# A change to a kernel

A Trainium2 kernel in raw Bass. Each change is traced through the code before it is run; then its result is given, and at the end why.

## The inputs

The reference program's inputs, by name, type and shape:

~~~text
r_dense_t: float32 [512, 256]
ids: int32 [512, 26]
tbl_0: float32 [1000, 64]
tbl_1: float32 [125000, 64]
tbl_2: float32 [1000, 64]
tbl_3: float32 [12500, 64]
tbl_4: float32 [12500, 64]
tbl_5: float32 [12500, 64]
tbl_6: float32 [1000, 64]
tbl_7: float32 [12500, 64]
tbl_8: float32 [1000, 64]
tbl_9: float32 [1250, 64]
tbl_10: float32 [125000, 64]
tbl_11: float32 [1250, 64]
tbl_12: float32 [1250, 64]
tbl_13: float32 [1000, 64]
tbl_14: float32 [1000, 64]
tbl_15: float32 [1250, 64]
tbl_16: float32 [1000, 64]
tbl_17: float32 [1250, 64]
tbl_18: float32 [125000, 64]
tbl_19: float32 [1000, 64]
tbl_20: float32 [1250, 64]
tbl_21: float32 [1000, 64]
tbl_22: float32 [12500, 64]
tbl_23: float32 [1000, 64]
tbl_24: float32 [1000, 64]
tbl_25: float32 [1000, 64]
W_top1: float32 [768, 512]
b_top1: float32 [512]
W_top2: float32 [512, 256]
b_top2: float32 [256]
W_top3: float32 [256, 1]
L0_rec_Wd: float32 [128, 256]
L0_rec_gd: float32 [128]
L0_rec_bd: float32 [128]
L0_rec_Ws: float32 [128, 64]
L0_rec_gs: float32 [128]
L0_rec_bs: float32 [128]
L0_rec_Wsi: float32 [32, 26]
L0_rec_gsi: float32 [32]
L0_rec_bsi: float32 [32]
L0_rec_Wl: float32 [512, 528]
L0_rec_gl: float32 [512]
L0_rec_bl: float32 [512]
~~~

## The kernel

This version passes the check below. Parts that the changes do not touch are left out, as marked.

~~~python
from contextlib import ExitStack
import numpy as np
import concourse.bass as bass
from concourse import mybir
ALU = mybir.AluOpType
ACT = mybir.ActivationFunctionType
AX = mybir.AxisListType
F32 = mybir.dt.float32
I32 = mybir.dt.int32
P = 128
VOCAB = [1000, 125000, 1000, 12500, 12500, 12500, 1000, 12500, 1000, 1250, 125000, 1250, 1250, 1000,
         1000, 1250, 1000, 1250, 125000, 1000, 1250, 1000, 12500, 1000, 1000, 1000]
NF = len(VOCAB)
D = 64
EW = 128
PR = 32
B = 512
CHUNKS = B // P
HALF = P // 2
TILES = HALF * NF // P
QUARTERS = 4
QB = HALF // QUARTERS
SLOTS = CHUNKS * QUARTERS
SPAN = 6
MAXD = 512
USED = 384
DENSE = 256
H1 = 512
H2 = 256
BANDS = 4
BAND = PR // BANDS
MOMENTS = PR + 2
KU = USED // P
KD = DENSE // P
EPS = 1e-5
def pair_pieces():
    pieces, at = [], 0
# ... lines 38 to 45 left out
PIECES = pair_pieces()
KZ = PIECES[-1][0] + 1
MOVES = 16 * (len(PIECES) + 1)
LAST_BY_SP = [piece for piece in PIECES if piece[0] % 2 == 0]
LAST_BY_ACT = [piece for piece in PIECES if piece[0] % 2 == 1]
def first_sample(t):
    return P * t // NF
def tiles_of(q):
    end = [-(-(q1 + 1) * QB * NF // P) for q1 in range(QUARTERS)]
    begin = end[q - 1] if q else 0
    return begin, end[q] - begin
def mix_parts(q):
    parts = []
    for t in range(TILES):
        lo = max(q * QB, first_sample(t))
        hi = min((q + 1) * QB, (P * (t + 1) - 1) // NF + 1)
        if lo < hi:
            parts.append((t, lo - first_sample(t), lo - q * QB, hi - lo))
    return parts
PACK = {}
# ... lines 66 to 69 left out
PACKED = max(end for _, end in PACK.values())
PAIR_PACK = {}
# ... lines 72 to 75 left out
PAIR_COLUMNS = max(end for _, end in PAIR_PACK.values())
def tower(nc, table, ids, offs, small, row_w, owner, dense_t, wd_t, pairs, wl, w1, w2, z_dram, s_dram, out):
    with ExitStack() as ctx:
        def sb(name, shape, dt=F32):
            return ctx.enter_context(nc.sbuf_tensor(name, shape, dt))
        def psum(name, shape):
            return ctx.enter_context(nc.psum_tensor(name, shape, F32))
        def sem(name):
            return ctx.enter_context(nc.semaphore(name))
        turn_ps = psum("turn_ps", [P, 512])
        quad_ps = psum("quad_ps", [P, 512])
        mix_ps = psum("mix_ps", [P, 512])
        dots_ps = psum("dots_ps", [P, 512])
        proj_ps = psum("proj_ps", [P, 2, 512])
        o_ps = psum("o_ps", [P, 512])
        o_turn_ps = psum("o_turn_ps", [P, 512])
        dense_ps = [o_ps[:], o_turn_ps[:], o_ps[:], o_turn_ps[:]]
        x_ps = dots_ps
        xsum_ps = dots_ps
        moment_ps = o_ps[0:MOMENTS, :]
        h1_ps = [quad_ps[:], mix_ps[:], turn_ps[:], proj_ps[:, 0, :]]
        h2_ps = [dots_ps[:], proj_ps[:, 1, :]]
        h2_last_ps = o_turn_ps
        y_ps = o_ps[:, 0:CHUNKS]
        ids_sb = sb("ids_sb", [P, CHUNKS * TILES * 2], I32)
        offs_sb = sb("offs_sb", [P, CHUNKS * TILES * 2], I32)
        rows_sb = sb("rows_sb", [P, CHUNKS * TILES * 2], I32)
        e_rows = sb("e_rows", [P, CHUNKS, TILES, 2 * D])
        e_unit = sb("e_unit", [P, TILES, 2 * D])
        e_cols = sb("e_cols", [P, 2, 4 * P])
        e_prod = sb("e_prod", [P, 4 * 2, D])
        var_n = sb("var_n", [P, 8])
        std_n = sb("std_n", [P, 8])
# ... lines 109 to 122 left out
        eye_sb, ws_sb, wsi_sb, gs_sb, gd_sb, bd_sb, gl_sb, bl_sb, b1_sb, b2_sb, w3_sb = (
            small_sb[:, begin:end] for begin, end in PACK.values())
# ... lines 125 to 159 left out
        w1_sb = sb("w1_sb", [P, KU + KD, H1])
        w2_sb = sb("w2_sb", [P, H1 // P, H2])
        o_sq = sb("o_sq", [P, MAXD])
        o_var = sb("o_var", [P, 1])
        o_std = sb("o_std", [P, 1])
        o_rstd = sb("o_rstd", [P, 1])
        o_unit = sb("o_unit", [P, USED])
        o_sb = sb("o_sb", [P, KU, B])
        h1_dense = sb("h1_dense", [P, H1 // P, B])
        h1_sb = sb("h1_sb", [P, H1 // P, B])
        h2_sb = sb("h2_sb", [P, H2 // P, B])
        y_out = sb("y_out", [P, CHUNKS])
        ids_in, small_in, mixw_in, dense_in = sem("ids_in"), sem("small_in"), sem("mixw_in"), sem("dense_in")
        w1_in, wl_in, w2_in, out_done = sem("w1_in"), sem("wl_in"), sem("w2_in"), sem("out_done")
        pairs_in, w1_dense_in = sem("pairs_in"), sem("w1_dense_in")
        gathered = [[sem(f"gathered{chunk}_{q}") for q in range(QUARTERS)] for chunk in range(CHUNKS)]
        rows_ready = sem("rows_ready")
        consts = sem("consts")
        prep_dve, prep_pe, prep_act = sem("prep_dve"), sem("prep_pe"), sem("prep_act")
        turned, cols_ready, quad_done, var_ready, std_ready, unit_ready = (
            sem(n) for n in ("turned", "cols_ready", "quad_done", "var_ready", "std_ready", "unit_ready"))
        mixed, f_ready, projected, sq_ready, ssq_ready, stdp_ready = (
            sem(n) for n in ("mixed", "f_ready", "projected", "sq_ready", "ssq_ready", "stdp_ready"))
        y_ready, x_placed, dotted, z_saved, z_moved = (
# ... lines 184 to 188 left out
        xsum_done, xsum_saved, pick_ready, moment_done, moment_saved, moment_ready = (
            sem(n) for n in ("xsum_done", "xsum_saved", "pick_ready", "moment_done", "moment_saved", "moment_ready"))
        o_done, osq_done, ostd_done, orstd_done, o_scaled, o_turned, o_saved, x_ready, moments_ready = (
            sem(n) for n in ("o_done", "osq_done", "ostd_done", "orstd_done", "o_scaled", "o_turned",
                             "o_saved", "x_ready", "moments_ready"))
        wl_summed, z_out = sem("wl_summed"), sem("z_out")
        dense_done, dense_saved, wl_mean_ready, wl_ready, h1_summed, o_saved_dve = (
            sem(n) for n in ("dense_done", "dense_saved", "wl_mean_ready", "wl_ready", "h1_summed", "o_saved_dve"))
        h1_done, h1_ready, h2_done, h2_ready, top_done, y_done = (
            sem(n) for n in ("h1_done", "h1_ready", "h2_done", "h2_ready", "top_done", "y_done"))
        block = ctx.enter_context(nc.Block())
        def place(s):
            return s // QUARTERS, s % QUARTERS
        def wait(eng, semaphore, count):
            if not isinstance(count, int) or count > 0:
                eng.wait_ge(semaphore, count)
        def is_last(chunk):
            return isinstance(chunk, int) and chunk == CHUNKS - 1
        def o_turned_to(chunk, j):
            if is_last(chunk) and j == KU - 1:
                return h1_ps[H1 // P - 1][:, 0:P]
            return o_turn_ps[:, P * j:P * (j + 1)]
        def read_piece(eng, chunk, pairs_on_rows, piece, semaphore):
            t, row, band, pair, number = piece
            eng.dma_start(pairs_on_rows[row:row + number, t, :, :],
                          z_dram[chunk, band, :, :].rearrange("(k p) (c g) -> (p c) k g", k=4, g=PR)[pair:pair + number, :, :]
                          ).then_inc(semaphore, 16)
        def read_moments(eng, chunk, semaphore):
            eng.dma_start(moments[0:PR, chunk, :, :], s_dram[chunk, :, :].rearrange("(k p) g -> p k g", k=4)
                          ).then_inc(semaphore, 16)
        @block.sync
        def _(sp):
            sp.dma_start(ids_sb[:], ids).then_inc(ids_in, 16)
            sp.dma_start(offs_sb[:], offs).then_inc(ids_in, 16)
            sp.dma_start(small_sb[:], small).then_inc(small_in, 16)
            sp.dma_start(wd_sb[:], wd_t).then_inc(dense_in, 16)
            sp.dma_start(dense_sb[:], dense_t).then_inc(dense_in, 16)
            sp.dma_start(w1_sb[:, KU:KU + KD, :], w1[:, KU:KU + KD, :]).then_inc(w1_dense_in, 16)
            sp.dma_start(row_w_sb[:], row_w).then_inc(mixw_in, 16)
            sp.dma_start(owner_sb[:], owner).then_inc(mixw_in, 16)
            sp.dma_start(pairs_sb[:], pairs).then_inc(pairs_in, 16)
            for q in range(3):
                sp.wait_ge(gathered[0][q], 32 * tiles_of(q)[1])
                begin, end = q * KZ // 3, (q + 1) * KZ // 3
                sp.dma_start(wl_sb[:, begin:end, :], wl[:, begin:end, :]).then_inc(wl_in, 16)
            sp.wait_ge(gathered[0][3], 32 * tiles_of(3)[1])
            sp.dma_start(w1_sb[:, 0:KU, :], w1[:, 0:KU, :]).then_inc(w1_in, 16)
            sp.dma_start(w2_sb[:], w2).then_inc(w2_in, 16)
            def write_z(chunk):
                sp.wait_ge(z_saved, chunk * QUARTERS + QUARTERS)
                mine = z_mine[:, bass.ds(chunk, 1), :, :]
                sp.dma_start(z_dram[bass.ds(chunk, 1), :, :, :].rearrange("s b p n -> p (s b) n"),
                             mine[:, :, 1:PR + 1, :].rearrange("p s (b c) g -> p (s b) (c g)", b=BANDS)).then_inc(z_out, 16)
                sp.dma_start(s_dram[bass.ds(chunk, 1), :, :].rearrange("s p g -> p (s g)"),
                             mine[:, :, 0, :].rearrange("p s g -> p (s g)")).then_inc(z_out, 16)
                sp.wait_ge(z_out, chunk * 32 + 32)
            def read_z(chunk):
                for piece in PIECES:
                    read_piece(sp, chunk, z_pairs, piece, z_moved)
                read_moments(sp, chunk, z_moved)
            write_z(0)
            read_z(0)
            for chunk in range(1, CHUNKS - 1):
                write_z(chunk)
                sp.wait_ge(o_done, chunk)
                sp.wait_ge(moments_ready, chunk)
                read_z(chunk)
            last = CHUNKS - 1
            sp.wait_ge(z_saved, SLOTS)
            sp.dma_start(z_dram[last, :, :, :].rearrange("b p n -> p b n"),
                         z_mine[:, last, 1:PR + 1, :].rearrange("p (b c) g -> p b (c g)", b=BANDS)).then_inc(z_last_out, 16)
            sp.wait_ge(z_last_out, 16)
            for piece in LAST_BY_SP:
                read_piece(sp, last, z_last, piece, z_last_in[piece[0]])
            sp.wait_ge(s_last_out, 16)
            read_moments(sp, last, s_last_in)
            sp.wait_ge(y_done, 1)
            sp.dma_start(out, y_out[:]).then_inc(out_done, 16)
            sp.wait_ge(out_done, 16)
        @block.gpsimd
        def _(pool):
            pool.memset(ones[:], 1.0).then_inc(consts, 1)
            pool.memset(eps[:], EPS).then_inc(consts, 1)
            pool.memset(gram[:], 0.0).then_inc(consts, 1)
            pool.memset(proj_w[:], 0.0).then_inc(consts, 1)
            pool.memset(feats[:, :, :, 0], 1.0).then_inc(consts, 1)
            pool.wait_ge(rows_ready, 1)
            def after_round(i):
                if i >= 1:
                    pool.wait_ge(dotted, i)
                elif i == 0:
                    pool.wait_ge(mixed, 1)
            for chunk in range(CHUNKS):
                for q in range(QUARTERS):
                    after_round(chunk * QUARTERS + q - 2)
                    t0, nt = tiles_of(q)
                    for t in range(t0, t0 + nt):
                        for ab in range(2):
                            col = (chunk * TILES + t) * 2 + ab
                            pool.indirect_dma_start(
                                out=e_rows[:, chunk, t, D * ab:D * (ab + 1)], out_offset=None, in_=table,
                                in_offset=bass.IndirectOffsetOnAxis(ap=rows_sb[:, col:col + 1], axis=0),
                            ).then_inc(gathered[chunk][q], 16)
        @block.tensor
        def _(pe):
# ... lines 294 to 296 left out
            pe.matmul(quad_ps[:, 0:PR], ones[0:NF, :], wsi_c[:], start=True, stop=True).then_inc(prep_pe, 1)
            pe.transpose(turn_ps[:, 0:D], ws_c[:], eye_sb[0:D, 0:D]).then_inc(prep_pe, 1)
            pe.wait_ge(prep_act, 2)
            pe.matmul(mix_ps[:, 0:D], ws_rows[:].rearrange("p a d -> p (a d)"), ws_rows[:, 0, :], start=True,
                      stop=True).then_inc(prep_pe, 1)
            pe.wait_ge(prep_act, 3)
            pe.transpose(o_turn_ps[0:D, 0:EW], ws_grows[:], eye_sb).then_inc(prep_pe, 1)
            pe.wait_ge(dense_in, 32)
            pe.wait_ge(prep_dve, 3)
            for j in range(KD):
                mm = pe.matmul(x_ps[:], wd_c[:, j, :], dense_sb[:, j, :], start=(j == 0), stop=(j == KD - 1))
            mm.then_inc(prep_pe, 1)
            def top_dense(j):
                if j >= 2:
                    pe.wait_ge(dense_saved, j - 1)
                for c in range(KD):
                    mm = pe.matmul(dense_ps[j], w1_sb[:, KU + c, P * j:P * (j + 1)], dense_sb[:, c, :],
                                   start=(c == 0), stop=(c == KD - 1))
                mm.then_inc(dense_done, 1)
            pe.wait_ge(w1_dense_in, 16)
            top_dense(0)
            pe.wait_ge(prep_act, 6)
            pe.matmul(proj_ps[:, 1, :], ones[:], x_sq[:], start=True, stop=True).then_inc(prep_pe, 1)
            def sum_x():
                pe.wait_ge(x_ready, 1)
                pe.matmul(xsum_ps[:], ones[:], x_sb[:], start=True, stop=True).then_inc(xsum_done, 1)
            def weigh_moments(first, number):
                pe.wait_ge(wl_in, 16 * 3)
                pe.wait_ge(pick_ready, 1)
                pe.wait_ge(dense_saved, H1 // P)
                for c in range(first, first + number):
                    mm = pe.matmul(moment_ps, pick[:, c, :], wl_sb[:, c, :], start=(c == 0), stop=(c == KZ - 1))
                if first + number == KZ:
                    mm.then_inc(moment_done, 1)
            def turn(s):
                chunk, q = place(s)
                t0, nt = tiles_of(q)
                pe.wait_ge(gathered[chunk][q], 32 * nt)
                wait(pe, cols_ready, s)
                for t in range(nt):
                    mm = pe.transpose(turn_ps[:, P * t:P * (t + 1)], e_rows[:, chunk, t0 + t, :], eye_sb)
                mm.then_inc(turned, 1)
            def mix(s):
                _, q = place(s)
                pe.wait_ge(unit_ready, s + 1)
                wait(pe, f_ready, 2 * s)
                for n, (t, lo, at, number) in enumerate(mix_parts(q)):
                    mm = pe.matmul(mix_ps[:, PR * at:PR * (at + number)], e_unit[:, t, :],
                                   mixw_sb[:, t, lo:lo + number, :].rearrange("k b p -> k (b p)"),
                                   start=(n == 0), stop=(n == len(mix_parts(q)) - 1), skip_group_check=True)
                mm.then_inc(mixed, 1)
            def quad(s):
                _, q = place(s)
                _, nt = tiles_of(q)
                pe.wait_ge(cols_ready, s + 1)
                wait(pe, var_ready, s)
                for t in range(nt):
                    mm = pe.matmul(quad_ps[:, P * t:P * (t + 1)], e_cols[:, q % 2, P * t:P * (t + 1)], gram[:],
                                   start=True, stop=True)
                mm.then_inc(quad_done, 1)
            def dots(s):
                _, q = place(s)
                if s == 0:
                    pe.wait_ge(xsum_saved, 1)
                pe.wait_ge(y_ready, 2 * s + 2)
                pe.wait_ge(x_placed, s + 1)
                wait(pe, z_saved, s)
                for g in range(2 * QB // 4):
                    for k in range(4):
                        f = feats[:, q % 2, 4 * g + k, :]
                        mm = pe.matmul(dots_ps[PR * k:PR * (k + 1), (PR + 1) * g:(PR + 1) * (g + 1)], f[:, 2:PR + 2],
                                       f[:, 0:PR + 1], start=True, stop=True)
                mm.then_inc(dotted, 1)
            def project(s, ab):
                _, q = place(s)
                wait(pe, y_ready, 2 * s - 1 + ab)
                pe.wait_ge(f_ready, 2 * s + ab + 1)
                pe.matmul(proj_ps[:, ab, :], proj_w[:], f_sb[:, q % 2, ab, :], start=True,
                          stop=True).then_inc(projected, 1)
            def linear(chunk, part=range(KZ + 1)):
                pe.wait_ge(wl_ready, KZ)
                pe.wait_ge(moment_ready, 1)
                wait(pe, o_scaled, chunk)
                if not is_last(chunk):
                    pe.wait_ge(z_moved, chunk * MOVES + MOVES)
                pairs_on_rows, moments_on_rows = (z_last, moment_last) if is_last(chunk) else (z_pairs, moment_cols)
                for c in part:
                    if is_last(chunk) and c < KZ:
                        pe.wait_ge(z_last_in[c], 16 * sum(piece[0] == c for piece in PIECES))
                    if c < KZ:
                        pe.matmul(o_ps[:], pairs_on_rows[:, c, :, :].rearrange("p k g -> p (k g)"), wl_sb[:, c, :],
                                  start=(c == 0), stop=False)
                    else:
                        pe.wait_ge(moments_ready, chunk + 1)
                        pe.matmul(o_ps[:], moments_on_rows[:], moment_w[:], start=False, stop=True).then_inc(o_done, 1)
            def turn_o(chunk):
                pe.wait_ge(o_scaled, chunk + 1)
                wait(pe, o_saved, chunk)
                if is_last(chunk):
                    pe.wait_ge(h1_summed, H1 // P)
                for j in range(KU):
                    mm = pe.transpose(o_turned_to(chunk, j), o_unit[:, P * j:P * (j + 1)], eye_sb)
                mm.then_inc(o_turned, 1)
            def top_1(j, first, number):
                for c in range(KU):
                    mm = pe.matmul(h1_ps[j][:, P * first:P * (first + number)], w1_sb[:, c, P * j:P * (j + 1)],
                                   o_sb[:, c, P * first:P * (first + number)], start=(c == 0), stop=(c == KU - 1))
                return mm
            for i in range(SLOTS - 1):
                turn(i)
                if i >= 1:
                    project(i - 1, 0)
                quad(i)
                if i >= 1:
                    project(i - 1, 1)
                mix(i)
                if i == 1:
                    sum_x()
                if i < 3:
                    top_dense(i + 1)
                if i == 3:
                    weigh_moments(0, 3)
                if i == 4:
                    weigh_moments(3, KZ - 3)
                if i in (6, 10):
                    linear(i // 4 - 1, range(0, 3))
                if i in (7, 11):
                    linear(i // 4 - 1, range(3, KZ + 1))
                if i in (9, 13):
                    turn_o(i // 4 - 2)
                if i == SLOTS - 2:
                    linear(CHUNKS - 2, range(0, 4))
                    project(i, 0)
                    project(i, 1)
                if i >= 1:
                    dots(i - 1)
            last = SLOTS - 1
            turn(last)
            quad(last)
            linear(CHUNKS - 2, range(4, KZ + 1))
            mix(last)
            dots(last - 1)
            project(last, 0)
            project(last, 1)
            pe.wait_ge(w1_in, 16)
            pe.wait_ge(o_saved, CHUNKS - 2)
            pe.wait_ge(var_ready, SLOTS)
            pe.wait_ge(cols_ready, SLOTS)
            top_1(0, 0, CHUNKS - 2)
            turn_o(CHUNKS - 2)
            top_1(1, 0, CHUNKS - 2)
            top_1(2, 0, CHUNKS - 2)
            dots(last)
            pe.wait_ge(o_saved, CHUNKS - 1)
            for j in range(3):
                top_1(j, CHUNKS - 2, 1).then_inc(h1_done, 1)
            top_1(3, 0, CHUNKS - 1).then_inc(h1_done, 1)
            def top_2(first, number, turn, part=range(H1 // P)):
                for c in part:
                    pe.wait_ge(h1_ready, H1 // P * turn + c + 1)
                    for j in range(H2 // P):
                        to = (h2_last_ps[:, P * j:P * (j + 1)] if turn else h2_ps[j][:, P * first:P * (first + number)])
                        mm = pe.matmul(to, w2_sb[:, c, P * j:P * (j + 1)],
                                       h1_sb[:, c, P * first:P * (first + number)],
                                       start=(c == 0 and not (turn and j)),
                                       stop=(c == H1 // P - 1), skip_group_check=True)
                        if c == H1 // P - 1:
                            mm.then_inc(h2_done, 1)
            def top_3(first, number, turn):
                pe.wait_ge(h2_ready, H2 // P * (turn + 1))
                for chunk in range(first, first + number):
                    for c in range(H2 // P):
                        mm = pe.matmul(y_ps[:, chunk:chunk + 1], h2_sb[:, c, P * chunk:P * (chunk + 1)], w3_sb[:, c:c + 1],
                                       start=(c == 0), stop=(c == H2 // P - 1))
                return mm
            pe.wait_ge(w2_in, 16)
            pe.wait_ge(z_saved, SLOTS)
            top_2(0, CHUNKS - 1, 0, range(0, 2))
            linear(CHUNKS - 1)
            top_2(0, CHUNKS - 1, 0, range(2, 3))
            turn_o(CHUNKS - 1)
            top_2(0, CHUNKS - 1, 0, range(3, 4))
            pe.wait_ge(o_saved, CHUNKS)
            pe.wait_ge(o_saved_dve, 1)
            for j in range(H1 // P):
                top_1(j, CHUNKS - 1, 1).then_inc(h1_done, 1)
            top_2(CHUNKS - 1, 1, 1)
            top_3(0, CHUNKS - 1, 0)
            top_3(CHUNKS - 1, 1, 1).then_inc(top_done, 1)
        @block.scalar
        def _(act):
            act.wait_ge(consts, 5)
            act.activation(x_std[:, 0:1], eps[:, 0:1], ACT.Sqrt)
            act.wait_ge(small_in, 16)
            act.wait_ge(prep_pe, 1)
            for half in range(2):
                for ab in range(2):
                    last = act.copy(f_sb[D:P, half, ab, :].rearrange("p (b q) -> p b q", q=PR),
                                    quad_ps[D:P, 0:PR].unsqueeze(1).to_broadcast([P - D, QB, PR]))
            last.then_inc(prep_act, 1)
            act.wait_ge(prep_pe, 2)
            act.copy(ws_rows[:], turn_ps[:, 0:D].unsqueeze(1).to_broadcast([P, 2, D])).then_inc(prep_act, 1)
            act.activation(ws_grows[:], turn_ps[:, 0:D], ACT.Copy, scale=gs_sb[:, 0:1]).then_inc(prep_act, 1)
            act.wait_ge(prep_pe, 3)
            act.copy(gram[0:D, 0:D], mix_ps[0:D, 0:D])
            act.copy(gram[D:P, D:P], mix_ps[D:P, 0:D]).then_inc(prep_act, 1)
            act.wait_ge(prep_pe, 4)
            act.copy(proj_w[D:D + 1, :], ws_sb[D:D + 1, :])
            act.copy(proj_w[0:D, :], o_turn_ps[0:D, 0:EW]).then_inc(prep_act, 1)
            act.wait_ge(prep_pe, 5)
            act.activation(x_sq[:], x_ps[:], ACT.Square).then_inc(prep_act, 1)
            act.wait_ge(prep_pe, 6)
            act.activation(x_std[:], proj_ps[:, 1, :], ACT.Sqrt, bias=eps[:, 0:1], scale=1.0 / EW).then_inc(prep_act, 1)
            def save_dense(j):
                act.wait_ge(dense_done, j + 1)
                act.copy(h1_dense[:, j, :], dense_ps[j]).then_inc(dense_saved, 1)
            save_dense(0)
            def square(s, ab):
                wait(act, ssq_ready, 2 * (s - 1) + ab + 1)
                act.wait_ge(projected, 2 * s + ab + 1)
                act.activation(y_sq[:, QB * ab:QB * (ab + 1), :].rearrange("p b q -> p (b q)"),
                               proj_ps[:, ab, :], ACT.Square).then_inc(sq_ready, 1)
            def save_cols(s):
                _, q = place(s)
                _, nt = tiles_of(q)
                act.wait_ge(turned, s + 1)
                wait(act, quad_done, s - 1)
                act.copy(e_cols[:, q % 2, 0:P * nt], turn_ps[:, 0:P * nt]).then_inc(cols_ready, 1)
            def save_f(s):
                _, q = place(s)
                act.wait_ge(mixed, s + 1)
                wait(act, projected, 2 * s - 2)
                for ab in range(2):
                    act.copy(f_sb[0:D, q % 2, ab, :], mix_ps[D * ab:D * (ab + 1), :]).then_inc(f_ready, 1)
            def root_n(s):
                act.wait_ge(var_ready, s + 1)
                act.activation(std_n[:], var_n[:], ACT.Sqrt, bias=eps[:, 0:1], scale=1.0 / EW).then_inc(std_ready, 1)
            def root_p(s):
                act.wait_ge(ssq_ready, 2 * s + 2)
                act.activation(std_p[:], var_p[:], ACT.Sqrt, bias=eps[:, 0:1], scale=1.0 / PR).then_inc(stdp_ready, 1)
# ... lines 537 to 545 left out
            def save_z(s):
                chunk, q = place(s)
                act.wait_ge(dotted, s + 1)
                n = 2 * QB // 4
                act.copy(z_mine[:, bass.ds(chunk, 1), :, n * q:n * (q + 1)].rearrange("p s c g -> p (s c) g"),
                         dots_ps[:, 0:(PR + 1) * n].rearrange("p (g c) -> p c g", c=PR + 1)).then_inc(z_saved, 1)
            def save_xsum():
                act.wait_ge(xsum_done, 1)
                act.copy(moments[PR:PR + 1, :, :, :].rearrange("p s k g -> p (s k g)"),
                         xsum_ps[PR:PR + 1, :]).then_inc(xsum_saved, 1)
            def save_moment_w():
                act.wait_ge(moment_done, 1)
                act.activation(moment_w[:], moment_ps, ACT.Copy, scale=gsi_m[0:MOMENTS, :]).then_inc(moment_saved, 1)
            def gain_wl(first, number):
                act.wait_ge(wl_mean_ready, 1)
                act.wait_ge(moment_done, 1)
                for c in range(first, first + number):
                    act.activation(wl_sb[:, c, :], wl_sb[:, c, :], ACT.Identity, bias=wl_bias[:, c:c + 1],
                                   scale=wl_gain[:, c:c + 1]).then_inc(wl_ready, 1)
            def take_moments(chunk):
                if is_last(chunk):
                    act.wait_ge(s_last_in, 16)
                else:
                    act.wait_ge(z_moved, chunk * MOVES + MOVES)
                    wait(act, o_done, chunk)
                act.copy((moment_last if is_last(chunk) else moment_cols)[:],
                         moments[:, chunk, :, :].rearrange("p k g -> p (k g)")).then_inc(moments_ready, 1)
            def square_o(chunk):
                act.wait_ge(o_done, chunk + 1)
                act.activation(o_sq[:], o_ps[:], ACT.Square, accum_out=o_var[:]).then_inc(osq_done, 1)
            def root_o(chunk):
                act.wait_ge(osq_done, chunk + 1)
                act.activation(o_std[:], o_var[:], ACT.Sqrt, bias=eps[:, 0:1], scale=1.0 / MAXD).then_inc(ostd_done, 1)
            def scale_o(chunk):
                act.wait_ge(orstd_done, chunk + 1)
                act.activation(o_unit[:], o_ps[:, 0:USED], ACT.Copy, scale=o_rstd[:, 0:1]).then_inc(o_scaled, 1)
            def save_o(chunk):
                act.wait_ge(o_turned, chunk + 1)
                for j in range(KU - 1 if is_last(chunk) else KU):
                    last_copy = act.activation(o_sb[:, j, P * chunk:P * (chunk + 1)], o_turned_to(chunk, j),
                                               ACT.Identity, bias=bl_sb[:, j:j + 1], scale=gl_sb[:, j:j + 1])
                last_copy.then_inc(o_saved, 1)
            def end_round(i):
                square(i, 1)
                place_x(i)
                root_p(i)
            for i in range(SLOTS - 1):
# ... lines 593 to 600 left out
                    save_xsum()
                if i < 3:
                    save_dense(i + 1)
                if i == 4:
                    save_moment_w()
                if i == 5:
                    gain_wl(0, KZ)
                if i in (6, 10, 14):
                    take_moments((i - 6) // 4)
                if i in (8, 12):
                    square_o(i // 4 - 2)
                    root_o(i // 4 - 2)
                    scale_o(i // 4 - 2)
                if i in (9, 13):
                    save_o(i // 4 - 2)
                if i == SLOTS - 2:
                    square(i, 0)
                    end_round(i)
                if i >= 1:
                    save_z(i - 1)
            last = SLOTS - 1
            save_cols(last)
            root_n(last)
# ... lines 624 to 627 left out
            save_z(last - 1)
            square(last, 0)
            square(last, 1)
            root_p(last)
            save_o(CHUNKS - 2)
            save_z(last)
            act.wait_ge(z_saved, SLOTS)
            act.dma_start(s_dram[CHUNKS - 1, :, :], z_mine[:, CHUNKS - 1, 0, :]).then_inc(s_last_out, 16)
            def relu_1(j, first, number, turn):
                act.wait_ge(h1_summed, H1 // P * turn + j + 1)
                at = slice(P * first, P * (first + number))
                act.activation(h1_sb[:, j, at], h1_dense[:, j, at], ACT.Relu,
                               bias=b1_sb[:, j:j + 1]).then_inc(h1_ready, 1)
            def relu_2(j, first, number, turn):
                act.wait_ge(h2_done, H2 // P * 2 if turn else j + 1)
                at = slice(P * first, P * (first + number))
                act.activation(h2_sb[:, j, at], h2_last_ps[:, P * j:P * (j + 1)] if turn else h2_ps[j][:, at], ACT.Relu,
                               bias=b2_sb[:, j:j + 1]).then_inc(h2_ready, 1)
            for j in range(3):
                relu_1(j, 0, CHUNKS - 1, 0)
            act.wait_ge(z_last_out, 16)
            for piece in LAST_BY_ACT:
                read_piece(act, CHUNKS - 1, z_last, piece, z_last_in[piece[0]])
            relu_1(3, 0, CHUNKS - 1, 0)
            take_moments(CHUNKS - 1)
            square_o(CHUNKS - 1)
            root_o(CHUNKS - 1)
            scale_o(CHUNKS - 1)
            save_o(CHUNKS - 1)
            relu_2(0, 0, CHUNKS - 1, 0)
            for j in range(H1 // P):
                relu_1(j, CHUNKS - 1, 1, 1)
            for j in range(H2 // P):
                relu_2(j, CHUNKS - 1, 1, 1)
            act.wait_ge(top_done, 1)
            act.copy(y_out[:], y_ps).then_inc(y_done, 1)
        @block.vector
        def _(dve):
            links = [0]
            def link(instruction):
                links[0] += 1
                instruction.then_inc(chain, 1)
                dve.wait_ge(chain, links[0])
            def centre(out, in_, mean, width):
                link(dve.tensor_reduce(mean, in_, AX.X, ALU.add))
                link(dve.tensor_scalar(mean, mean, 1.0 / width, None, ALU.mult))
                return dve.tensor_tensor(out, in_, mean.unsqueeze(2).to_broadcast(list(in_.shape)), ALU.subtract)
            dve.wait_ge(ids_in, 32)
            dve.tensor_tensor(rows_sb[:], ids_sb[:], offs_sb[:], ALU.add).then_inc(rows_ready, 1)
            dve.wait_ge(small_in, 16)
            centre(ws_c[:].unsqueeze(1), ws_sb[0:D, :].unsqueeze(1), ws_mean[:], EW).then_inc(prep_dve, 1)
# ... lines 679 to 690 left out
            def norm_x():
                dve.wait_ge(prep_act, 7)
                link(dve.reciprocal(x_rstd[:], x_std[:]))
                link(dve.tensor_tensor(x_unit[:], x_ps[:], x_rstd[:], ALU.mult))
                dve.tensor_scalar(x_sb[:], x_unit[:], gd_sb[:, 0:1], bd_sb[:, 0:1], ALU.mult,
                                  ALU.add).then_inc(x_ready, 1)
            def variance_p(s, ab):
                wait(dve, stdp_ready, s)
                dve.wait_ge(sq_ready, 2 * s + ab + 1)
                dve.tensor_reduce(var_p[:, QB * ab:QB * (ab + 1)], y_sq[:, QB * ab:QB * (ab + 1), :], AX.X,
                                  ALU.add).then_inc(ssq_ready, 1)
            def variance_n(s):
                chunk, q = place(s)
                t0, nt = tiles_of(q)
                dve.wait_ge(quad_done, s + 1)
                wait(dve, std_ready, s)
                dve.wait_ge(gathered[chunk][q], 32 * nt)
                dve.tensor_tensor(e_prod[:, 0:2 * nt, :].rearrange("p a d -> p (a d)"), quad_ps[:, 0:P * nt],
                                  e_rows[:, chunk, t0:t0 + nt, :].rearrange("p t d -> p (t d)"), ALU.mult).then_inc(prod_done, 1)
                dve.wait_ge(prod_done, s + 1)
                dve.tensor_reduce(var_n[:, 0:2 * nt], e_prod[:, 0:2 * nt, :], AX.X, ALU.add).then_inc(var_ready, 1)
            def invert_p(s):
                dve.wait_ge(stdp_ready, s + 1)
                dve.reciprocal(rstd_p[:], std_p[:]).then_inc(rstdp_done, 1)
            def norm_p(s):
                _, q = place(s)
                wide = [P, QB, PR]
                dve.wait_ge(rstdp_done, s + 1)
                wait(dve, dotted, s - 1)
                for ab in range(2):
                    dve.tensor_tensor(feats[:, q % 2, QB * ab:QB * (ab + 1), 2:PR + 2],
                                      proj_ps[:, ab, :].rearrange("p (b q) -> p b q", q=PR),
                                      rstd_p[:, QB * ab:QB * (ab + 1)].unsqueeze(2).to_broadcast(wide),
                                      ALU.mult).then_inc(y_ready, 1)
            def norm_n(s):
# ... lines 726 to 731 left out
                dve.tensor_tensor(e_unit[:, t0:t0 + nt, :].rearrange("p t (a d) -> p (t a) d", d=D),
                                  e_rows[:, chunk, t0:t0 + nt, :].rearrange("p t (a d) -> p (t a) d", d=D),
                                  rstd_n[:, 0:2 * nt].unsqueeze(2).to_broadcast([P, 2 * nt, D]),
                                  ALU.mult).then_inc(unit_ready, 1)
            def mean_wl(first, number):
                dve.wait_ge(wl_in, 16 * 3)
                dve.tensor_reduce(wl_mean[:, first:first + number], wl_sb[:, first:first + number, :], AX.X,
                                  ALU.add).then_inc(wl_summed, 1)
                if first + number == KZ:
                    dve.wait_ge(wl_summed, 2)
                    link(dve.tensor_scalar(wl_mean[:], wl_mean[:], -1.0 / MAXD, None, ALU.mult))
                    dve.tensor_tensor(wl_bias[:], wl_mean[:], wl_gain[:], ALU.mult).then_inc(wl_mean_ready, 1)
            def choose_moments():
                dve.wait_ge(pairs_in, 16)
                shape = [P, KZ, MOMENTS]
                link(dve.tensor_tensor(pick_p[:], is_p.rearrange("p (k m) -> p k m", m=MOMENTS),
                                       bsi_c.unsqueeze(2).to_broadcast(shape), ALU.mult))
                link(dve.tensor_tensor(pick_c[:], is_c.rearrange("p (k m) -> p k m", m=MOMENTS),
                                       bsi_p.unsqueeze(2).to_broadcast(shape), ALU.mult))
                link(dve.tensor_tensor(pick[:], pick_p[:], pick_c[:], ALU.add))
                link(dve.tensor_tensor(one_w[:], bsi_p, bsi_c, ALU.mult))
                dve.tensor_scalar(pick[:, :, MOMENTS - 1], one_w[:], float(EW), None, ALU.mult).then_inc(pick_ready, 1)
                link(dve.tensor_tensor(wl_gain[:], gsi_p, gsi_c, ALU.mult))
            def centre_moment_w():
                dve.wait_ge(moment_saved, 1)
                link(dve.tensor_reduce(moment_mean[:], moment_w[:], AX.X, ALU.add))
                link(dve.tensor_scalar(moment_mean[:], moment_mean[:], 1.0 / MAXD, None, ALU.mult))
                dve.tensor_scalar(moment_w[:], moment_w[:], moment_mean[:, 0:1], None,
                                  ALU.subtract).then_inc(moment_ready, 1)
            def invert_o(chunk):
                dve.wait_ge(ostd_done, chunk + 1)
                dve.reciprocal(o_rstd[:], o_std[:]).then_inc(orstd_done, 1)
            def save_o(chunk):
                j = KU - 1
                dve.wait_ge(o_turned, chunk + 1)
                dve.tensor_scalar(o_sb[:, j, P * chunk:P * (chunk + 1)], o_turned_to(chunk, j),
                                  gl_sb[:, j:j + 1], bl_sb[:, j:j + 1], ALU.mult, ALU.add).then_inc(o_saved_dve, 1)
            def scale_o(chunk):
                dve.wait_ge(orstd_done, chunk + 1)
                dve.tensor_scalar(o_unit[:], o_ps[:, 0:USED], o_rstd[:, 0:1], None, ALU.mult).then_inc(o_scaled, 1)
            def relu_2(j, first, number):
                dve.wait_ge(h2_done, j + 1)
                at = slice(P * first, P * (first + number))
                dve.tensor_scalar(h2_sb[:, j, at], h2_ps[j][:, at], b2_sb[:, j:j + 1], 0.0, ALU.add,
                                  ALU.max).then_inc(h2_ready, 1)
            for i in range(SLOTS):
                variance_n(i)
                if 1 <= i < SLOTS - 1:
                    variance_p(i - 1, 0)
                norm_n(i)
                if 1 <= i < SLOTS - 1:
                    variance_p(i - 1, 1)
                    invert_p(i - 1)
                    norm_p(i - 1)
                if i == SLOTS - 2:
                    variance_p(i, 0)
                    variance_p(i, 1)
                    invert_p(i)
                    norm_p(i)
                if i == 0:
                    norm_x()
                if i in (8, 12):
                    invert_o(i // 4 - 2)
                if i == 1:
                    choose_moments()
                if i == 3:
                    mean_wl(0, 3)
                if i == 4:
                    mean_wl(3, KZ - 3)
                if i == 5:
                    centre_moment_w()
            last = SLOTS - 1
            invert_o(CHUNKS - 2)
            scale_o(CHUNKS - 2)
            variance_p(last, 0)
            variance_p(last, 1)
            invert_p(last)
            norm_p(last)
            def add_dense(first, number, turn):
                for j in range(H1 // P):
                    dve.wait_ge(h1_done, H1 // P * turn + j + 1)
                    at = slice(P * first, P * (first + number))
                    dve.tensor_tensor(h1_dense[:, j, at], h1_ps[j][:, at], h1_dense[:, j, at],
                                      ALU.add).then_inc(h1_summed, 1)
            add_dense(0, CHUNKS - 1, 0)
            invert_o(CHUNKS - 1)
            save_o(CHUNKS - 1)
            relu_2(1, 0, CHUNKS - 1)
            add_dense(CHUNKS - 1, 1, 1)
def kernel(**inputs):
    import concourse.bacc as bacc
    from concourse.bass_utils import run_bass_kernel_spmd
    a = {k: np.asarray(v) for k, v in inputs.items()}
    def by_partition(m):
        return np.ascontiguousarray(m.reshape(-1, P, m.shape[1]).transpose(1, 0, 2))
    def columns(v):
        return np.ascontiguousarray(v.reshape(-1, P).T)
    order = np.arange(B).reshape(CHUNKS, 2, QUARTERS, QB // 4, 4).transpose(0, 4, 2, 1, 3).reshape(-1)
    small = np.zeros((P, PACKED), np.float32)
    def put(name, v):
        begin, end = PACK[name]
        small[:v.shape[0], begin:end] = v
# ... lines 834 to 850 left out
    first = np.array([first_sample(t) for t in range(TILES)])[:, None]
    owner = ((sample - first)[:, :, None] == np.arange(SPAN)).astype(np.float32).transpose(1, 0, 2)
    p_of, c_of = np.zeros((P, KZ), int), np.zeros((P, KZ), int)
    for t, row, band, pair, number in PIECES:
# ... lines 855 to 880 left out
        "wl": wl,
        "w1": by_partition(np.concatenate([w1[:USED], w1[MAXD:]])),
        "w2": by_partition(a["W_top2"]),
    }
    nc = bacc.Bacc("TRN2", target_bir_lowering=False, num_devices=1)
    args = [nc.dram_tensor(f"{name}_dram", v.shape, mybir.dt.from_np(v.dtype), kind="ExternalInput").ap()
            for name, v in arrays.items()]
    args.append(nc.dram_tensor("z_dram", (CHUNKS, BANDS, P, BAND * PR), F32).ap())
    args.append(nc.dram_tensor("s_dram", (CHUNKS, P, PR), F32).ap())
    args.append(nc.dram_tensor("out_dram", (P, CHUNKS), F32, kind="ExternalOutput").ap())
    tower(nc, *args)
    r = run_bass_kernel_spmd(nc, [{f"{name}_dram": v for name, v in arrays.items()}], core_ids=[0])
    y = np.empty((B, 1), np.float32)
    y[order, 0] = r.results[0]["out_dram"].T.reshape(-1)
    return y
~~~

## The check

Each version is built for the chip and then run in the instruction-level simulator with its race detector on. The run must end, and the outputs must be finite and agree with the reference within bounds. A version can fail by a data race, a semaphore race, a deadlock, NaN or inf, wrong values, a read of memory that it has not written, or a refusal by the build. The simulator fills memory that was never written with NaN and refuses most reads of bytes that still belong to an earlier tile.

## Change 1, to the kernel above

~~~diff
--- before.py
+++ after.py
@@ -96,7 +96,9 @@
         h1_ps = [quad_ps[:], mix_ps[:], turn_ps[:], proj_ps[:, 0, :]]
         h2_ps = [dots_ps[:], proj_ps[:, 1, :]]
         h2_last_ps = o_turn_ps
-        y_ps = o_ps[:, 0:CHUNKS]
+        h1_early_ps = o_turn_ps
+        y_ps = dots_ps[0:1, P * (CHUNKS - 1):P * CHUNKS]
+        y_early_ps = proj_ps[0:1, 0, :]
         ids_sb = sb("ids_sb", [P, CHUNKS * TILES * 2], I32)
         offs_sb = sb("offs_sb", [P, CHUNKS * TILES * 2], I32)
         rows_sb = sb("rows_sb", [P, CHUNKS * TILES * 2], I32)
@@ -168,7 +170,7 @@
         h1_dense = sb("h1_dense", [P, H1 // P, B])
         h1_sb = sb("h1_sb", [P, H1 // P, B])
         h2_sb = sb("h2_sb", [P, H2 // P, B])
-        y_out = sb("y_out", [P, CHUNKS])
+        y_out = sb("y_out", [1, B])
         ids_in, small_in, mixw_in, dense_in = sem("ids_in"), sem("small_in"), sem("mixw_in"), sem("dense_in")
         w1_in, wl_in, w2_in, out_done = sem("w1_in"), sem("wl_in"), sem("w2_in"), sem("out_done")
         pairs_in, w1_dense_in = sem("pairs_in"), sem("w1_dense_in")
@@ -196,6 +198,7 @@
             sem(n) for n in ("dense_done", "dense_saved", "wl_mean_ready", "wl_ready", "h1_summed", "o_saved_dve"))
         h1_done, h1_ready, h2_done, h2_ready, top_done, y_done = (
             sem(n) for n in ("h1_done", "h1_ready", "h2_done", "h2_ready", "top_done", "y_done"))
+        early_done, early_added, top_early_done = (sem(n) for n in ("early_done", "early_added", "top_early_done"))
         block = ctx.enter_context(nc.Block())
         def place(s):
             return s // QUARTERS, s % QUARTERS
@@ -262,7 +265,7 @@
                 read_piece(sp, last, z_last, piece, z_last_in[piece[0]])
             sp.wait_ge(s_last_out, 16)
             read_moments(sp, last, s_last_in)
-            sp.wait_ge(y_done, 1)
+            sp.wait_ge(y_done, 2)
             sp.dma_start(out, y_out[:]).then_inc(out_done, 16)
             sp.wait_ge(out_done, 16)
         @block.gpsimd
@@ -392,6 +395,10 @@
             def turn_o(chunk):
                 pe.wait_ge(o_scaled, chunk + 1)
                 wait(pe, o_saved, chunk)
+                if chunk == 1:
+                    pe.wait_ge(early_added, 2)
+                if chunk == 2:
+                    pe.wait_ge(early_added, 3)
                 if is_last(chunk):
                     pe.wait_ge(h1_summed, H1 // P)
                 for j in range(KU):
@@ -402,6 +409,13 @@
                     mm = pe.matmul(h1_ps[j][:, P * first:P * (first + number)], w1_sb[:, c, P * j:P * (j + 1)],
                                    o_sb[:, c, P * first:P * (first + number)], start=(c == 0), stop=(c == KU - 1))
                 return mm
+            def top_early(chunk, j):
+                pe.wait_ge(w1_in, 16)
+                pe.wait_ge(o_saved, chunk + 1)
+                for c in range(KU):
+                    mm = pe.matmul(h1_early_ps[:, P * j:P * (j + 1)], w1_sb[:, c, P * j:P * (j + 1)],
+                                   o_sb[:, c, P * chunk:P * (chunk + 1)], start=(c == 0), stop=(c == KU - 1))
+                return mm
             for i in range(SLOTS - 1):
                 turn(i)
                 if i >= 1:
@@ -409,6 +423,15 @@
                 quad(i)
                 if i >= 1:
                     project(i - 1, 1)
+                if i in (6, 10, 14):
+                    linear(i // 4 - 1, range(0, 2))
+                if i in (7, 11):
+                    linear(i // 4 - 1, range(3, 5))
+                if i in (8, 12):
+                    turn_o(i // 4 - 2)
+                if i in (9, 13):
+                    top_early(i // 4 - 2, 0)
+                    top_early(i // 4 - 2, 1)
                 mix(i)
                 if i == 1:
                     sum_x()
@@ -418,39 +441,39 @@
                     weigh_moments(0, 3)
                 if i == 4:
                     weigh_moments(3, KZ - 3)
-                if i in (6, 10):
-                    linear(i // 4 - 1, range(0, 3))
+                if i in (6, 10, 14):
+                    linear(i // 4 - 1, range(2, 3))
                 if i in (7, 11):
-                    linear(i // 4 - 1, range(3, KZ + 1))
+                    linear(i // 4 - 1, range(5, KZ + 1))
                 if i in (9, 13):
-                    turn_o(i // 4 - 2)
+                    top_early(i // 4 - 2, 2).then_inc(early_done, 1)
+                if i == 10:
+                    top_early(0, 3).then_inc(early_done, 1)
                 if i == SLOTS - 2:
-                    linear(CHUNKS - 2, range(0, 4))
                     project(i, 0)
                     project(i, 1)
                 if i >= 1:
                     dots(i - 1)
             last = SLOTS - 1
             turn(last)
+            linear(CHUNKS - 2, range(3, 4))
             quad(last)
             linear(CHUNKS - 2, range(4, KZ + 1))
+            dots(last - 1)
             mix(last)
-            dots(last - 1)
             project(last, 0)
             project(last, 1)
             pe.wait_ge(w1_in, 16)
-            pe.wait_ge(o_saved, CHUNKS - 2)
             pe.wait_ge(var_ready, SLOTS)
             pe.wait_ge(cols_ready, SLOTS)
-            top_1(0, 0, CHUNKS - 2)
             turn_o(CHUNKS - 2)
-            top_1(1, 0, CHUNKS - 2)
-            top_1(2, 0, CHUNKS - 2)
+            pe.wait_ge(o_saved, CHUNKS - 1)
+            pe.wait_ge(f_ready, 2 * SLOTS)
+            for j in range(2):
+                top_1(j, CHUNKS - 2, 1).then_inc(h1_done, 1)
             dots(last)
-            pe.wait_ge(o_saved, CHUNKS - 1)
-            for j in range(3):
-                top_1(j, CHUNKS - 2, 1).then_inc(h1_done, 1)
-            top_1(3, 0, CHUNKS - 1).then_inc(h1_done, 1)
+            top_1(2, CHUNKS - 2, 1).then_inc(h1_done, 1)
+            top_1(3, 1, CHUNKS - 2).then_inc(h1_done, 1)
             def top_2(first, number, turn, part=range(H1 // P)):
                 for c in part:
                     pe.wait_ge(h1_ready, H1 // P * turn + c + 1)
@@ -464,24 +487,21 @@
                             mm.then_inc(h2_done, 1)
             def top_3(first, number, turn):
                 pe.wait_ge(h2_ready, H2 // P * (turn + 1))
-                for chunk in range(first, first + number):
-                    for c in range(H2 // P):
-                        mm = pe.matmul(y_ps[:, chunk:chunk + 1], h2_sb[:, c, P * chunk:P * (chunk + 1)], w3_sb[:, c:c + 1],
-                                       start=(c == 0), stop=(c == H2 // P - 1))
+                for c in range(H2 // P):
+                    mm = pe.matmul(y_ps if turn else y_early_ps[:, P * first:P * (first + number)], w3_sb[:, c:c + 1],
+                                   h2_sb[:, c, P * first:P * (first + number)], start=(c == 0), stop=(c == H2 // P - 1))
                 return mm
             pe.wait_ge(w2_in, 16)
             pe.wait_ge(z_saved, SLOTS)
-            top_2(0, CHUNKS - 1, 0, range(0, 2))
+            top_2(0, CHUNKS - 1, 0)
             linear(CHUNKS - 1)
-            top_2(0, CHUNKS - 1, 0, range(2, 3))
+            top_3(0, CHUNKS - 1, 0).then_inc(top_early_done, 1)
             turn_o(CHUNKS - 1)
-            top_2(0, CHUNKS - 1, 0, range(3, 4))
             pe.wait_ge(o_saved, CHUNKS)
             pe.wait_ge(o_saved_dve, 1)
             for j in range(H1 // P):
                 top_1(j, CHUNKS - 1, 1).then_inc(h1_done, 1)
             top_2(CHUNKS - 1, 1, 1)
-            top_3(0, CHUNKS - 1, 0)
             top_3(CHUNKS - 1, 1, 1).then_inc(top_done, 1)
         @block.scalar
         def _(act):
@@ -607,11 +627,11 @@
                     gain_wl(0, KZ)
                 if i in (6, 10, 14):
                     take_moments((i - 6) // 4)
+                if i in (7, 11):
+                    square_o(i // 4 - 1)
+                    root_o(i // 4 - 1)
+                    scale_o(i // 4 - 1)
                 if i in (8, 12):
-                    square_o(i // 4 - 2)
-                    root_o(i // 4 - 2)
-                    scale_o(i // 4 - 2)
-                if i in (9, 13):
                     save_o(i // 4 - 2)
                 if i == SLOTS - 2:
                     square(i, 0)
@@ -634,6 +654,7 @@
             act.wait_ge(z_saved, SLOTS)
             act.dma_start(s_dram[CHUNKS - 1, :, :], z_mine[:, CHUNKS - 1, 0, :]).then_inc(s_last_out, 16)
             def relu_1(j, first, number, turn):
+                act.wait_ge(early_added, 3)
                 act.wait_ge(h1_summed, H1 // P * turn + j + 1)
                 at = slice(P * first, P * (first + number))
                 act.activation(h1_sb[:, j, at], h1_dense[:, j, at], ACT.Relu,
@@ -649,18 +670,18 @@
             for piece in LAST_BY_ACT:
                 read_piece(act, CHUNKS - 1, z_last, piece, z_last_in[piece[0]])
             relu_1(3, 0, CHUNKS - 1, 0)
+            relu_2(0, 0, CHUNKS - 1, 0)
             take_moments(CHUNKS - 1)
             square_o(CHUNKS - 1)
             root_o(CHUNKS - 1)
             scale_o(CHUNKS - 1)
             save_o(CHUNKS - 1)
-            relu_2(0, 0, CHUNKS - 1, 0)
             for j in range(H1 // P):
                 relu_1(j, CHUNKS - 1, 1, 1)
             for j in range(H2 // P):
                 relu_2(j, CHUNKS - 1, 1, 1)
             act.wait_ge(top_done, 1)
-            act.copy(y_out[:], y_ps).then_inc(y_done, 1)
+            act.copy(y_out[:, P * (CHUNKS - 1):B], y_ps).then_inc(y_done, 1)
         @block.vector
         def _(dve):
             links = [0]
@@ -774,6 +795,14 @@
                 at = slice(P * first, P * (first + number))
                 dve.tensor_scalar(h2_sb[:, j, at], h2_ps[j][:, at], b2_sb[:, j:j + 1], 0.0, ALU.add,
                                   ALU.max).then_inc(h2_ready, 1)
+            early = [0]
+            def add_early(chunk, j, number):
+                early[0] += 1
+                dve.wait_ge(early_done, early[0])
+                at = slice(P * chunk, P * (chunk + 1))
+                dve.tensor_tensor(h1_dense[:, j:j + number, at],
+                                  h1_early_ps[:, P * j:P * (j + number)].rearrange("p (j b) -> p j b", b=P),
+                                  h1_dense[:, j:j + number, at], ALU.add).then_inc(early_added, 1)
             for i in range(SLOTS):
                 variance_n(i)
                 if 1 <= i < SLOTS - 1:
@@ -790,8 +819,12 @@
                     norm_p(i)
                 if i == 0:
                     norm_x()
-                if i in (8, 12):
-                    invert_o(i // 4 - 2)
+                if i in (7, 11):
+                    invert_o(i // 4 - 1)
+                if i in (9, 13):
+                    add_early(i // 4 - 2, 0, 3)
+                if i == 10:
+                    add_early(0, 3, 1)
                 if i == 1:
                     choose_moments()
                 if i == 3:
@@ -810,13 +843,15 @@
             def add_dense(first, number, turn):
                 for j in range(H1 // P):
                     dve.wait_ge(h1_done, H1 // P * turn + j + 1)
-                    at = slice(P * first, P * (first + number))
+                    at = slice(P * (first if turn or j < 3 else 1), P * (first + number))
                     dve.tensor_tensor(h1_dense[:, j, at], h1_ps[j][:, at], h1_dense[:, j, at],
                                       ALU.add).then_inc(h1_summed, 1)
-            add_dense(0, CHUNKS - 1, 0)
+            add_dense(CHUNKS - 2, 1, 0)
+            relu_2(1, 0, CHUNKS - 1)
             invert_o(CHUNKS - 1)
             save_o(CHUNKS - 1)
-            relu_2(1, 0, CHUNKS - 1)
+            dve.wait_ge(top_early_done, 1)
+            dve.tensor_copy(y_out[:, 0:P * (CHUNKS - 1)], y_early_ps[:, 0:P * (CHUNKS - 1)]).then_inc(y_done, 1)
             add_dense(CHUNKS - 1, 1, 1)
 def kernel(**inputs):
     import concourse.bacc as bacc
@@ -887,9 +922,9 @@
             for name, v in arrays.items()]
     args.append(nc.dram_tensor("z_dram", (CHUNKS, BANDS, P, BAND * PR), F32).ap())
     args.append(nc.dram_tensor("s_dram", (CHUNKS, P, PR), F32).ap())
-    args.append(nc.dram_tensor("out_dram", (P, CHUNKS), F32, kind="ExternalOutput").ap())
+    args.append(nc.dram_tensor("out_dram", (1, B), F32, kind="ExternalOutput").ap())
     tower(nc, *args)
     r = run_bass_kernel_spmd(nc, [{f"{name}_dram": v for name, v in arrays.items()}], core_ids=[0])
     y = np.empty((B, 1), np.float32)
-    y[order, 0] = r.results[0]["out_dram"].T.reshape(-1)
+    y[order, 0] = r.results[0]["out_dram"].reshape(-1)
     return y
~~~

### Trace

1. The hunks, in order.
   - PSUM names: `h1_early_ps = o_turn_ps`; `y_ps` becomes `dots_ps[0:1, 384:512]`; `y_early_ps = proj_ps[0:1, 0, :]`.
   - `y_out` becomes [1, 512]; three new semaphores; SP waits `y_done` for 2.
   - PE: `turn_o` gains `early_added` waits; new `top_early`; `linear` is cut into smaller parts; `turn_o` moves to rounds 8 and 12; the tail is reordered; `top_3` swaps its operands.
   - ACT: `square_o`, `root_o`, `scale_o` move to rounds 7 and 11, `save_o` to 8 and 12; `relu_1` waits `early_added` 3; `relu_2(0)` moves up.
   - DVE: `add_early`, `invert_o` at 7 and 11, narrower `add_dense`, `relu_2(1)` earlier, a `tensor_copy` to `y_out`.
   - Host: `out_dram` is (1, 512).

2. Is every `linear` part issued once and in order? Chunk 0: round 6 gives 0-1 then 2, round 7 gives 3-4 then 5..KZ. Chunk 1 does the same at 10 and 11. Chunk 2: round 14 gives 0-1 and 2, then 3 after `turn(15)`, then 4..KZ. With `MAXD` 512 and 351 pairs in four-wide k blocks, `weigh_moments(3, KZ - 3)` and thirds of KZ only need KZ above 5. The index cover is complete provided KZ is at least 5; if KZ were 5, range(5, 6) would still hold the closing moment matmul.

3. Deadlock question for `linear(0)` in round 6 before `mix(6)`. It waits `wl_ready` KZ (ACT round 5 `gain_wl`), `moment_ready` (DVE round 5), and `z_moved` MOVES. `z_moved` needs `z_saved` 4, saved in ACT round 4 from `dots(3)`. None needs PE `mix(6)`. Chunk 1 at round 10 needs `z_saved` 8 (ACT round 8), SP's `o_done` 1 (PE round 7) and `moments_ready` 1 (ACT round 6, whose `take_moments(0)` waits only `z_moved`). `o_scaled` 1 comes from ACT round 7. No cycle there.

4. Round 7: the closing matmul waits `moments_ready` 1, ACT end of round 6. Does ACT round 6 need PE round 7? ACT's `end_round` lines are partly left out, but they concern squares of earlier projections. `square_o(0)` in ACT round 7 waits `o_done` 1, which PE issues after `mix(7)`. `root_o`, then DVE `invert_o(0)` at the end of its round 7 waiting `ostd_done`, then ACT `scale_o`. DVE round 7 needs `projected` for slot 6 through ACT squares placed before this in the round. ACT `save_z(6)` follows and needs PE `dots(6)`, whose `y_ready` comes from DVE `norm_p(6)`, before `invert_o`. This closes.

5. Round 8: PE `turn_o(0)` sits after `project(7, 1)`, and waits `o_scaled` 1, set in ACT round 7. ACT `save_o(0)` in round 8 waits `o_turned` 1. PE round 9 `top_early(0, 0)` waits `o_saved` 1 and `w1_in` 16, then writes columns 0:128 of `o_turn_ps`. That bank was read by `save_o(0)`, ordered by `o_saved`. The ACT copies on `o_saved` increment only on the last copy; ACT is strict FIFO per the Trainium skill's PSUM page.

6. Does `w1_in` arrive without PE progress? SP waits `gathered[0][3]` and issues it before `write_z(0)`. Gathers of chunk 0 slot 3 wait `dotted` 1 at most. Good.

7. Accumulation bits in the shared bank. `top_early(0, j)` runs j = 0, 1, 2 in sequence, each a closed group; a later `start` clears bits, not data, by the PSUM page. Columns already complete survive. j = 3 in round 10 writes columns 384:512 of the same bank.

8. Does `top_early(0, 3)` in PE collide with DVE reading that bank? DVE `add_early(0, 0, 3)` waits `early_done` 1 and reads columns 0:384 of `o_turn_ps` at the end of DVE round 9. PE issues `top_early(0, 3)` in round 10, after `mix(10)`, with no `early_added` wait. The waits inside it are `w1_in` and `o_saved`. Is there a transitive order?
   - PE round 10 `mix(10)` waits `unit_ready` 11, incremented by DVE `norm_n(10)`.
   - DVE `norm_n(10)` is issued after `add_early(0, 0, 3)` of round 9, on the same strict FIFO engine. The add is an earlier DVE instruction, and the skill's DRAIN text has a next op start after the pipe empties.
   So the read precedes. This is an order by DVE queue, used by the passing kernel in the same way for other reads such as `ssq_ready`.

9. `add_early(0, 3, 1)` at DVE round 10 waits `early_done` 2. PE reaches it in round 10 before `dots(9)`. DVE's round 10 items before it need `project(9)`, earlier on PE. `turn_o(1)` in round 12 waits `early_added` 2: given in DVE round 10. Closes.

10. Chunk 1: `top_early(1, 0..2)` in round 13, `early_done` 3, `add_early(1, 0, 3)` in DVE round 13. `turn_o(2)` in the tail waits `early_added` 3. j = 3 of chunk 1 is left to `top_1(3, 1, 2)`, covering chunks 1-2, and `add_dense` uses start 1 for j = 3. Every (chunk, j) is added once: chunk 0 j 0-3 early, chunk 1 j 0-2 early, the remainder in `add_dense`.

11. Does `h1_dense` hold its dense term before `add_early`? `save_dense(3)` on ACT precedes round 3's end, incrementing `dense_saved` 4; PE `weigh_moments` waits that, and PE's `early_done` follows. Also `o_turn_ps` as `dense_ps[3]` is done by then.

12. Tail. `linear(2)` part 3 follows `turn(15)`. `quad(15)` waits `cols_ready` 16 and `var_ready` 15. `dots(14)` now precedes `mix(15)`: needs `y_ready` 30 from DVE's round 14 `norm_p(14)`, and `z_saved` 14 from ACT's round 14. Then `mix(15)` needs `unit_ready` 16, DVE round 15, requiring `quad(15)`. ACT's lines 624-627 are left out; the order of `save_f(15)` against `square_o(2)` and `save_z(14)` is not shown. All of their PE inputs precede: `mix(15)` needs only DVE `norm_n(15)`, which needs ACT `root_n`. No cycle appears.

13. `turn_o(2)` waits `o_scaled` 3, from DVE `scale_o(2)` after `invert_o(2)`. `o_saved` 2 was set in ACT round 12. Then PE now waits `o_saved` 3 before `dots(15)`. ACT `save_o(2)` comes after `square(15, 0)`, `square(15, 1)` and `root_p(15)`; `root_p` waits `ssq_ready` 32 from DVE `variance_p(15)`, which follows `scale_o(2)`. The squares need `project(15)`, already issued. `save_o(2)` follows `turn_o(2)`. No cycle.

14. PSUM hazards of the earlier `top_1`. j = 0 writes `quad_ps`: `var_ready` 16 means DVE read it. j = 1 writes `mix_ps`: the new `f_ready` 32 closes `save_f(15)`. j = 2 writes `turn_ps`: `cols_ready` 16. j = 3 writes `proj_ps[:, 0]`: read by DVE `norm_p(15)` first half; `dots(15)` waits `y_ready` 32 before it, and ACT's square precedes that.

15. `top_2` for turn 0 writes `dots_ps` (after `z_saved` 16) and `proj_ps[:, 1]`, columns 0:384. `h1_ready` 4 needs all four `relu_1`; the fourth waits `h1_summed` 4 and follows ACT's DMA issue behind `z_last_out`, set by SP. No PE dependence on `linear(3)`. `relu_1` reads columns 0:384, covered by `early_added` 3 together with `h1_summed`.

16. `top_3(0)` writes `proj_ps[0:1, 0, 0:384]`, bank of `h1_ps[3]`. DVE's read for j = 3 gave `h1_summed` 4, then `relu_1(3)`, `h1_ready`, `top_2`. Closed. It waits `h2_ready` 2: ACT `relu_2(0)` now precedes `take_moments(3)`, DVE `relu_2(1)` precedes `invert_o(3)`. Shapes: w3 [128, 1] stationary, moving [128, 384], out [1, 384] in one bank.

17. `turn_o(3)` last piece goes to `proj_ps[:, 0, 0:128]`? Yes: `h1_ps[3][:, 0:P]` is `proj_ps[:, 0, 0:128]`, exactly where `y_early_ps` columns 0:128 now lie, on partition 0. PE issues `top_3(0)`, then `turn_o(3)`, whose waits are `o_scaled` 4, `o_saved` 3, `h1_summed` 4. None waits for DVE's `tensor_copy` from `y_early_ps`. On DVE that copy follows `save_o(3)`, which waits `o_turned` 4. So the j = 2 transpose overwrites row 0, columns 0:128 before the copy reads them.

18. Check of step 17: KU is 3, so `is_last(chunk) and j == KU - 1` fires at j = 2 and the output is a full 128x128. DVE order is `invert_o`, `save_o`, the `top_early_done` wait, `tensor_copy`. The overwrite is certain on every schedule: the copy cannot precede `o_turned` 4. Chunk 0's 128 outputs then hold row 0 of transposed `o_unit`, finite.

19. Is there also a race? The copy against the transpose is ordered by `o_turned`; `top_3` and the transpose share PE. Next, `top_1(3, 3, 1)` writes columns 384:512 of that bank, with `start` clearing bits only. Does it collide with the copy's read of 0:384? PE waits `o_saved_dve` 1, which is incremented before the copy, then issues j = 0..3. No wait on `y_done` stands before j = 3 on PE. The DVE copy runs after `save_o`, and `top_1(3)` is four groups later: a same-bank PE write and DVE read that no semaphore orders. The columns are disjoint, yet the PSUM page says any same bank and quadrant access at once collides.

20. Which is met first? The bank conflict of step 19 lies within the run and is unordered by any wait; a race detector with bank granularity reports it before outputs are compared. The check counts a PSUM bank conflict among data races. If its detector looks at bytes or actual overlap only, the overwrite of step 17 still yields wrong values in 128 outputs. The wrong values are certain on every schedule; the conflict depends on timing or detector grain, as three groups of three matmuls separate the two. The forecast is failure by wrong values, with a bank race as the second possibility.

Verdict before the run: it gives wrong values (chance of passing: 3 in 100).

### Result

The version failed with a data race.

~~~text
PsumBankConflict: PSUM bank conflict (core 0): PE WRITE(proj_ps) and the earlier DVE READ(proj_ps) both use PSUM bank 4, partitions 0-31, and nothing orders them: the earlier instruction is DVE instruction #194 and engine PE is only synchronized with DVE instructions through #193.
Prior Instruction I-2549 : DVE TensorCopy wait:S[top_early_done]>=1 out=[dt.float32@y_out_set:[[512, 1], [1, 384]]] in=[dt.float32@proj_ps_set:[[1024, 1], [1, 384]]]  update:S[y_done]++1
Current Instruction I-1590 :  PE Matmult out=[dt.float32@proj_ps_set+384:[[1024, 128], [1, 128]]] in=[dt.float32@o_sb_set+384:[[1536, 128], [1, 128]], dt.float32@w1_sb_set+384:[[2560, 128], [1, 128]]] start_tensor_calc=True stop_tensor_calc=False tile_size=(128, 128) tile_position=(0, 0) 
~~~

## Trying a fix

Step 19 found this: the `TensorCopy` read of `y_early_ps` and `top_1(3, 3, 1)`, whose output starts at `proj_ps_set+384`, share bank 4 unordered. Moving `y_early_ps` to `proj_ps[0:1, 1, :]`, which nothing writes after `top_3(0)`, also cures step 17's overwrite.

~~~diff
--- before.py
+++ after.py
@@ -99,5 +99,5 @@
         h1_early_ps = o_turn_ps
         y_ps = dots_ps[0:1, P * (CHUNKS - 1):P * CHUNKS]
-        y_early_ps = proj_ps[0:1, 0, :]
+        y_early_ps = proj_ps[0:1, 1, :]
         ids_sb = sb("ids_sb", [P, CHUNKS * TILES * 2], I32)
         offs_sb = sb("offs_sb", [P, CHUNKS * TILES * 2], I32)
~~~

The new bank is `h2_ps[1]`. Its last reader, `relu_2(1)` on DVE, increments `h2_ready`, and `top_3(0)` waits for 2 before writing. The last `top_2` uses `h2_last_ps`, and the remaining `top_1` groups and `turn_o(3)` stay out of this bank, so the copy has it alone. No wait is added, hence no new deadlock. What remains is a fault after the first conflict, in the final `y_ps` path or output layout; both recount correctly. Chance of passing: 94 in 100.

The patched version passed the check.

The pass confirms that in `proj_ps[0:1, 1, :]` the copy meets no unordered write and the outputs agree, so step 17's overwrite is gone too; the patched version was not run on a chip. This cures the fault, adds no wait and gives up no part of the change. Another place would be the DVE order: the copy ahead of `save_o(CHUNKS - 1)`, with PE waiting for `y_done` 1 before `turn_o(CHUNKS - 1)`; that version was not run.

## Why change 1 failed

The deciding rule, given by the message and the Trainium skill's PSUM page alike, is bank × quadrant: disjoint columns do not separate two engines. `o_saved_dve` is incremented by `save_o`, one DVE instruction before the copy, so it cannot order the copy.

The second fault has its own rule: a PSUM result must be read before its bytes are written again. Program order on PE does not wait for a reader on DVE.

A run on a chip can be harmed: the PSUM page says overlapping accesses raise `PSUM_COLLISION` and corrupt reads. Whether these two overlap in time on a chip was not measured. In the original kernel `y_ps` lay in `o_ps` and this copy did not exist.

The trace in hindsight. Step 19 found the reported pair exactly. Step 20 misjudged it: "the conflict depends on timing or detector grain". It assumed that three intervening groups of matmuls might spare the pair, though distance is not an order. Step 20 itself said that the report precedes the comparison of outputs, then forecast otherwise. The missing wait is the same on every schedule.

Steps 17 and 18 name a second fault that the code bears out. Its wrong values were never run to a comparison: the first version stopped earlier, and the patched version lacks the fault, since `y_early_ps` left that bank.

Step 8 leans on the DRAIN text, which the VectorE page calls no data-visibility fence; DVE's strict FIFO and `unit_ready` are the better ground. Step 2's "351 pairs" has no support in the printed code, and its floors for KZ ("above 5", then "at least 5") disagree; the parts of `linear` also cover every index once at KZ = 4. Step 12's "`mix(15)` needs only DVE `norm_n(15)`" leaves out that `mix(15)` also waits for `f_ready` 30 from ACT.

To carry over. When a new engine read is placed in a PSUM bank and quadrant that another engine later writes, find a wait, direct or through other engines, on an increment made by that read or by a later compute instruction or drain of its engine; disjoint columns and intervening matmuls order nothing. A missing order is reported when the access runs, before outputs are compared.
